# Moving the first layer norm's normalisation from the Vector engine to GpSimd, and splitting the attention-output gather into a sum stage and a divide stage with earlier PSUM release

A Trainium2 kernel in raw Bass, reviewed for correctness before it was run.

## The reference

~~~python
import numpy as np
import jax
import jax.numpy as jnp
def _softmax(x, axis=-1):
    return jax.nn.softmax(x, axis=axis)
def _gelu(x):
    return jax.nn.gelu(x, approximate=True)
def _silu(x):
    return jax.nn.silu(x)
def _sigmoid(x):
    return jax.nn.sigmoid(x)
def _layernorm(x, axis=-1, eps=1e-05):
    m = jnp.mean(x, axis=axis, keepdims=True)
    v = jnp.var(x, axis=axis, keepdims=True)
    return (x - m) / jnp.sqrt(v + eps)
def _scatter_add(tgt, idx, src, axis=0):
    return tgt.at[idx].add(src)
def _segment_sum(src, seg, n):
    return jax.ops.segment_sum(src, seg, n)
kernel_name = 'mk_xattn_ffn_d1_seqx_r4_062af2'
def setup_inputs(seed: int=0):
    np.random.seed(seed)
    _w = jnp.asarray
    def _rec_inputs():
        import jax
        import jax.numpy as jnp
        _rk = jax.random.key(seed)
        x = -0.0002928 + 1 * jax.random.normal(jax.random.fold_in(_rk, 1), (2, 1024, 256), jnp.float32)
        _lenS = 1024 - jax.random.randint(jax.random.fold_in(_rk, 7), (2,), 0, max(1, 1024 // 4) + 1, jnp.int32)
        _lenS2 = 77 - jax.random.randint(jax.random.fold_in(_rk, 8), (2,), 0, max(1, 77 // 4) + 1, jnp.int32)
        _ctx_1024P = jax.random.normal(jax.random.fold_in(_rk, 11), (2, 16, 256), jnp.float32)
        _ctx_1024c = jax.random.dirichlet(jax.random.fold_in(_rk, 511), 0.3 * jnp.ones((16,), jnp.float32), (2, 77))
        _ctx_1024t = jnp.einsum('bsk,bkd->bsd', _ctx_1024c, _ctx_1024P)
        _ctx_1024t = _ctx_1024t * jax.lax.rsqrt(jnp.mean(jnp.square(_ctx_1024t)) + 1e-12) * 0.953939
        ctx_1024 = -1.39393e-06 + 0.999914 * (_ctx_1024t + 0.3 * jax.random.normal(jax.random.fold_in(_rk, 611), (2, 77, 256), jnp.float32))
        _validS = jnp.arange(1024)[None, :] < _lenS[:, None]
        _validS2 = jnp.arange(77)[None, :] < _lenS2[:, None]
        _causal = jnp.tril(jnp.ones((1024, 1024), dtype=bool))
        mask_1x1xSxS2_ik0 = jnp.where(jnp.broadcast_to(_validS2[0:1, None, None, :], (1, 1, 1024, 77)), 0, 1).astype(jnp.int32)
        return (x, ctx_1024, mask_1x1xSxS2_ik0)
    x, ctx_1024, mask_1x1xSxS2_ik0 = _rec_inputs()
    def _L0_xattn_setup():
        import jax, jax.numpy as jnp
        import numpy as np
        B, L, E, H = (2, 512, 256, 16)
        Dh = E // H
        key = jax.random.key(seed)
        ks = jax.random.split(key, 12)
        s = 0.02
        inp = {'x_q': jax.random.normal(ks[0], (B, L, E), jnp.float32), 'x_k': jax.random.normal(ks[1], (B, L, E), jnp.float32), 'x_v': jax.random.normal(ks[2], (B, L, E), jnp.float32), 'mask': jnp.tril(jnp.ones((L, L), jnp.int32))[None, None], 'Wq': jax.random.normal(ks[3], (E, E), jnp.float32) * s, 'bq': jnp.zeros((E,), jnp.float32), 'Wk': jax.random.normal(ks[4], (E, E), jnp.float32) * s, 'bk': jnp.zeros((E,), jnp.float32), 'Wv': jax.random.normal(ks[5], (E, E), jnp.float32) * s, 'bv': jnp.zeros((E,), jnp.float32), 'Wo': jax.random.normal(ks[6], (E, E), jnp.float32) * s, 'bo': jnp.zeros((E,), jnp.float32)}
        return inp
    _L0_xattn_all = _L0_xattn_setup()
    _L0_xattn_in = {k: v for k, v in _L0_xattn_all.items() if k in ('Wq', 'bq', 'Wk', 'bk', 'Wv', 'bv', 'Wo', 'bo')}
    del _L0_xattn_all
    def _L0_ffn_setup():
        import jax, jax.numpy as jnp
        import numpy as np
        B, S, D, H, E, K = (4, 512, 256, 1024, 8, 2)
        CAPACITY_FACTOR = 1.5
        C = int(CAPACITY_FACTOR * B * S * K / E)
        key = jax.random.key(seed)
        ks = jax.random.split(key, 6)
        x = jax.random.normal(ks[0], (B, S, D), dtype=jnp.float32)
        w_router = jax.random.normal(ks[1], (D, E), dtype=jnp.float32) * 0.02
        w1 = jax.random.normal(ks[2], (E, D, H), dtype=jnp.float32) * 0.02
        b1 = jnp.zeros((E, H), dtype=jnp.float32)
        w2 = jax.random.normal(ks[3], (E, H, D), dtype=jnp.float32) * 0.02
        b2 = jnp.zeros((E, D), dtype=jnp.float32)
        return {'x': x, 'w_router': w_router, 'w1': w1, 'b1': b1, 'w2': w2, 'b2': b2}
    _L0_ffn_all = _L0_ffn_setup()
    _L0_ffn_in = {k: v for k, v in _L0_ffn_all.items() if k in ('w_router', 'w1', 'b1', 'w2', 'b2')}
    del _L0_ffn_all
    return {'x': x, 'ctx_1024': ctx_1024, 'mask_1x1xSxS2_ik0': mask_1x1xSxS2_ik0, 'L0_xattn_Wq': _L0_xattn_in['Wq'], 'L0_xattn_bq': _L0_xattn_in['bq'], 'L0_xattn_Wk': _L0_xattn_in['Wk'], 'L0_xattn_bk': _L0_xattn_in['bk'], 'L0_xattn_Wv': _L0_xattn_in['Wv'], 'L0_xattn_bv': _L0_xattn_in['bv'], 'L0_xattn_Wo': _L0_xattn_in['Wo'], 'L0_xattn_bo': _L0_xattn_in['bo'], 'L0_ffn_w_router': _L0_ffn_in['w_router'], 'L0_ffn_w1': _L0_ffn_in['w1'], 'L0_ffn_b1': _L0_ffn_in['b1'], 'L0_ffn_w2': _L0_ffn_in['w2'], 'L0_ffn_b2': _L0_ffn_in['b2']}
def reference(x, ctx_1024, mask_1x1xSxS2_ik0, L0_xattn_Wq, L0_xattn_bq, L0_xattn_Wk, L0_xattn_bk, L0_xattn_Wv, L0_xattn_bv, L0_xattn_Wo, L0_xattn_bo, L0_ffn_w_router, L0_ffn_w1, L0_ffn_b1, L0_ffn_w2, L0_ffn_b2):
    import jax
    import jax.numpy as jnp
    def _L0_xattn_ref(x_q, x_k, x_v, mask, Wq, bq, Wk, bk, Wv, bv, Wo, bo):
        import jax, jax.numpy as jnp
        import numpy as np
        B, L, E, H = (2, 512, 256, 16)
        Dh = E // H
        N, Lq, _ = x_q.shape
        Lk = x_k.shape[1]
        q = (x_q @ Wq.T + bq).reshape(N, Lq, H, Dh).transpose(0, 2, 1, 3)
        k = (x_k @ Wk.T + bk).reshape(N, Lk, H, Dh).transpose(0, 2, 1, 3)
        v = (x_v @ Wv.T + bv).reshape(N, Lk, H, Dh).transpose(0, 2, 1, 3)
        scores = jnp.einsum('bhqd,bhkd->bhqk', q, k) / jnp.sqrt(jnp.float32(Dh))
        scores = jnp.where(mask == 0, jnp.float32(-1000000000.0), scores)
        attn = jax.nn.softmax(scores, axis=-1)
        out = jnp.einsum('bhqk,bhkd->bhqd', attn, v)
        out = out.transpose(0, 2, 1, 3).reshape(N, Lq, E)
        return out @ Wo.T + bo
    def _L0_ffn_ref(x, w_router, w1, b1, w2, b2):
        import jax, jax.numpy as jnp
        import numpy as np
        B, S, D, H, E, K = (4, 512, 256, 1024, 8, 2)
        CAPACITY_FACTOR = 1.5
        C = int(CAPACITY_FACTOR * B * S * K / E)
        Bs, Ss, Ds = x.shape
        N = Bs * Ss
        xf = x.reshape(N, Ds)
        logits = xf @ w_router
        probs = jax.nn.softmax(logits, axis=-1)
        gate, eidx = jax.lax.top_k(probs, K)
        gate = gate / jnp.sum(gate, axis=-1, keepdims=True)
        oh = jax.nn.one_hot(eidx, E, dtype=jnp.float32)
        ohf = oh.reshape(N * K, E)
        pos = jnp.cumsum(ohf, axis=0) - 1.0
        posk = jnp.sum(pos * ohf, axis=-1).reshape(N, K).astype(jnp.int32)
        keep = posk < C
        gate = gate * keep.astype(gate.dtype)
        e_flat = eidx.reshape(-1)
        p_flat = jnp.where(keep, posk, 0).reshape(-1)
        contrib = (xf[:, None, :] * keep[..., None].astype(xf.dtype)).reshape(N * K, Ds)
        expert_in = jnp.zeros((E, C, Ds), dtype=xf.dtype).at[e_flat, p_flat].add(contrib)
        h = jax.nn.relu(jnp.einsum('ecd,edh->ech', expert_in, w1) + b1[:, None, :])
        expert_out = jnp.einsum('ech,eho->eco', h, w2) + b2[:, None, :]
        tok = expert_out[e_flat, p_flat].reshape(N, K, -1)
        y = jnp.sum(tok * gate[..., None], axis=1)
        return y.reshape(Bs, Ss, -1)
    x = x + _L0_xattn_ref(_layernorm(x, axis=-1), ctx_1024, ctx_1024, mask_1x1xSxS2_ik0, L0_xattn_Wq, L0_xattn_bq, L0_xattn_Wk, L0_xattn_bk, L0_xattn_Wv, L0_xattn_bv, L0_xattn_Wo, L0_xattn_bo)
    x = x + _L0_ffn_ref(_layernorm(x, axis=-1), L0_ffn_w_router, L0_ffn_w1, L0_ffn_b1, L0_ffn_w2, L0_ffn_b2)
    return x
_drawn_inputs = setup_inputs
def setup_inputs(seed=0):
    import zlib
    import numpy as np
    out = dict(_drawn_inputs(seed))
    spreads = {'L0_xattn_bq': (0.0, 0.8),
     'L0_xattn_bk': (0.0, 0.8),
     'L0_xattn_bv': (0.0, 0.1),
     'L0_xattn_bo': (0.0, 0.1),
     'L0_ffn_b1': (0.0, 0.1),
     'L0_ffn_b2': (0.0, 0.1)}
    factors = {'L0_xattn_Wq': 8.0, 'L0_xattn_Wk': 7.331}
    for name, (base, spread) in spreads.items():
        noise = np.random.default_rng([zlib.crc32(name.encode()), seed]).standard_normal(out[name].shape)
        drawn = base * np.exp(spread * noise) if base else spread * noise
        out[name] = jnp.asarray(drawn.astype(out[name].dtype))
    for name, factor in factors.items():
        out[name] = (out[name] * factor).astype(out[name].dtype)
    return out
~~~

## The kernel before

This version passed the check below.

Parts that the change does not touch are left out, as marked.

~~~python
from contextlib import ExitStack
import concourse.bass as bass
from concourse import mybir
ALU = mybir.AluOpType
ACT = mybir.ActivationFunctionType
AX = mybir.AxisListType
F32 = mybir.dt.float32
F32R = mybir.dt.float32r
F16 = mybir.dt.float16
BF16 = mybir.dt.bfloat16
I32 = mybir.dt.int32
U32 = mybir.dt.uint32
P = 128
NEG = -1.0e30
EPS = 1e-5
class Count:
    def __init__(self, reg, scale=1, offset=0):
        self.reg, self.scale, self.offset = reg, scale, offset
    def __add__(self, n):
        return Count(self.reg, self.scale, self.offset + n)
    def __sub__(self, n):
        return self + -n
# ... lines 23 to 25 left out
def at(n):
# ... lines 27 to 29 left out
    return v + n.offset if n.offset else v
def later(n, first):
    return not isinstance(n, int) or n > first
def at_most(n, top):
    return max(0, min(n, top)) if isinstance(n, int) else n
def xattn_moe_kernel(nc, x, ctx_in, mask, Wq, bq, Wk, bk, Wv, bv, Wo, bo, w_router, w1, b1, w2, b2, out):
    NB, SQ, D = x.shape
    NK = ctx_in.shape[1]
    NE, _, HID = w1.shape
    NH = 16
    DH = D // NH
    KT = D // P
    MT = HID // P
    NTOK = NB * SQ
    NT = NTOK // P
    TPB = SQ // P
    G = 2
    GT = G * P
    NM = NT // G
    MPB = TPB // G
    HK = P // DH
    HU = 4
    UPT = NH // HU
    UPM = G * UPT
    CAP = int(1.5 * NTOK * 2 / NE)
    CH = 256
    CPE = CAP // CH
    NCH = NE * CPE
    SLOTS = NE * CAP
    VW = 3 * DH + 1
    UC = HU * NK
    KC = HK * NK
# ... lines 62 to 64 left out
    xe = nc.dram_tensor("expert_in", (SLOTS + 2 * NTOK, D), F32, kind="Internal").ap()
    eo = nc.dram_tensor("expert_out", (SLOTS, D), F32, kind="Internal").ap()
    xe_v = xe[0:SLOTS, :].rearrange("(c t p) d -> p c t d", t=G, p=P)
    eo_v = eo.rearrange("(c t p) d -> p c t d", t=G, p=P)
    with ExitStack() as es:
        def sb(name, shape, dt=F32):
            return es.enter_context(nc.sbuf_tensor(name, shape, dt))
        def sem(name):
            return es.enter_context(nc.semaphore(name))
# ... lines 74 to 93 left out
        GR = 6
# ... lines 95 to 179 left out
        kbl = hl[:].rearrange("p a b -> p (a b)")[:, 0:NB * KT * KC].rearrange("p (b r c) -> p b r c", b=NB, r=KT)
        ps = es.enter_context(nc.psum_tensor("ps", [P, 8, 512], F32))
        SC, PT, PV, TR, QB, WB = 0, 2, 4, 5, 6, 7
        def bank(i, k):
            return ps[:, i, :].rearrange("p (a b) -> p a b", a=k)
        S = {n: sem(n) for n in (
            "const_ready", "const_step", "x_loaded", "w_loaded", "w2_loaded", "small_loaded", "b2_loaded", "bias_loaded", "kb_head", "kb_rest", "v_split", "mask_loaded",
            "pe_setup", "act_setup", "dve_setup", "mask_ready",
            "xT_ready", "q_ready", "sc_ready", "pt_ready", "pv_ready", "oT_ready", "wo_ready", "x2T_ready",
            "lg_ready", "pos_ready",
            "stat_step", "rstd_ready", "rstd2_ready", "xn_ready", "xT_split", "xT_rest", "q_split", "q_rest",
            "max_ready", "exp_ready",
            "pth_ready", "ptl_ready", "osum_ready", "o_done", "oT_split", "oT_rest",
            "xbo_ready", "x1_ready", "stat2_step", "xn2_ready", "x2T_copied",
            "lg_copied", "top_ready", "tix_ready", "route_step", "oh_ready", "run_ready", "slot_ready", "pick_ready",
            "sk_ready", "scattered", "zero_done", "rows_ready", "osum_part", "vpart_step",
            "wraw_loaded0", "wraw_loaded1", "w_head", "w_rest", "xc_loaded0", "xc_loaded1", "fxT_ready", "fxT_head", "fxT_rest",
            "h_ready", "h_relu", "h_head", "h_rest", "y_ready", "y_copied", "y_stored0", "y_stored1",
            "gate_step", "gate_exp", "gate_ready", "gidx_step", "gidx_ready", "lower_added", "fin_ready",
            "fin_stored0", "fin_stored1",
        )}
        S.update({"gath%d" % i: sem("gath%d" % i) for i in range(GR)})
        block = es.enter_context(nc.Block())
        def vpart(i):
            return vcat[:, :, :, i * DH:(i + 1) * DH]
        def vview(t_):
            return t_.rearrange("p (b h d) -> p b h d", b=NB, h=NH)
# ... lines 207 to 224 left out
        def _(sp):
# ... lines 226 to 236 left out
            for i in range(SLOTS // P // 8):
                sp.dma_start(xz[:, i * 8 * D:(i + 1) * 8 * D].rearrange("p (r d) -> p r d", d=D),
                             zrow[:].unsqueeze(1).to_broadcast([P, 8, D])).then_inc(S["zero_done"], 16)
            def load_weights(e, half):
                if later(e, 0):
# ... lines 242 to 281 left out
        def _(pool):
# ... lines 283 to 293 left out
            g.iota(iota_e[:], pattern=[[1, NE]], base=0, channel_multiplier=0, allow_small_or_imprecise_dtypes=True)
            g.iota(base_e[:], pattern=[[CAP, NE]], base=0, channel_multiplier=0, allow_small_or_imprecise_dtypes=True)
            g.iota(dump[:], pattern=[[P, NT], [NTOK, 2]], base=SLOTS, channel_multiplier=1,
                   allow_small_or_imprecise_dtypes=True).then_inc(S["const_step"], 1)
# ... lines 298 to 304 left out
            g.affine_select(out=blockh[:], in_=blockh[:], compare_op=ALU.is_ge, fill=0.0, base=0,
                            pattern=[[-DH, HK]], channel_multiplier=1).then_inc(S["const_step"], 1)
            pool.wait_ge(S["const_step"], 2)
            g.affine_select(out=blockh[:], in_=blockh[:], compare_op=ALU.is_ge, fill=0.0, base=DH - 1,
                            pattern=[[DH, HK]], channel_multiplier=-1).then_inc(S["const_ready"], 1)
            def inverse_std(m_, r_, tag, done, n):
                pool.wait_ge(S[tag], at(2 * G * (n + 1)))
                wait_apart(pool)
                g.tensor_scalar(r_[:], m_[:, :, 1], EPS, None, ALU.add).then_inc(S[done], 1)
                pool.wait_ge(S[done], at(2 * n + 1))
                wait_apart(pool)
                g.tensor_tensor(r_[:], r_[:], mhalf[:], ALU.pow).then_inc(S[done], 1)
            inverse_std(mv, rstd, "stat_step", "rstd_ready", 0)
            def blocks(b):
                for r in range(KT):
                    ins = g.tensor_tensor(kbl[:, b, r, :].rearrange("p (h k) -> p h k", h=HK),
                                          ktl[:, r, b * NK:(b + 1) * NK].unsqueeze(1).to_broadcast([P, HK, NK]),
                                          blockh[:].unsqueeze(2).to_broadcast([P, HK, NK]), ALU.mult)
                ins.then_inc(S["kb_rest"], 1)
            pool.wait_ge(S["dve_setup"], 4)
            blocks(0)
            inverse_std(mv, rstd, "stat_step", "rstd_ready", 1)
            pool.wait_ge(S["vpart_step"], 1)
            for b in range(NB):
                ins = g.tensor_tensor(vview(vrest[:, 0, :])[:, b], vview(vf)[:, b], vpart(0)[:, b], ALU.subtract)
            ins.then_inc(S["vpart_step"], 1)
            pool.wait_ge(S["vpart_step"], 3)
            for b in range(NB):
                ins = g.tensor_tensor(vview(vrest[:, 1, :])[:, b], vview(vrest[:, 0, :])[:, b], vpart(1)[:, b], ALU.subtract)
            ins.then_inc(S["vpart_step"], 1)
            blocks(1)
            pool.wait_ge(S["zero_done"], at(16 * (SLOTS // P // 8)))
            def body(m):
                units, qn, pre, tail, slots = parts(m)
                if pre:
                    inverse_std(mv, rstd, "stat_step", "rstd_ready", m + 2)
                if tail:
                    n = m - 1
                    if later(n, 0):
                        pool.wait_ge(S["x1_ready"], at(n))
                        wait_apart(pool)
                    else:
                        pool.wait_ge(S["small_loaded"], at(16 * 3))
                    g.tensor_tensor(xbo[:], xs[:, bass.ds(at(n * G), G), :],
                                    bo_b[:].unsqueeze(1).to_broadcast([P, G, D]), ALU.add).then_inc(S["xbo_ready"], 1)
                if slots:
                    n = m - 2
                    base = n * 10
                    pool.wait_ge(S["oh_ready"], at(2 * (n + 1)))
                    wait_apart(pool)
                    g.tensor_tensor(run[:, 0, :], run[:, 1, :], ohs[:, 1, :], ALU.add).then_inc(S["route_step"], 1)
                    pool.wait_ge(S["route_step"], at(base + 1))
                    wait_apart(pool)
                    g.tensor_tensor(ohs[:], oh[:, :, 0, :], oh[:, :, 1, :], ALU.add).then_inc(S["route_step"], 1)
                    pool.wait_ge(S["route_step"], at(base + 2))
                    wait_apart(pool)
                    g.tensor_tensor(run[:, 1, :], run[:, 0, :], ohs[:, 0, :], ALU.add).then_inc(S["run_ready"], 1)
                    g.tensor_scalar(eb[:], ek[:], float(CAP), None, ALU.mult).then_inc(S["route_step"], 1)
                if slots:
                    pool.wait_ge(S["slot_ready"], at(n + 1))
                    wait_apart(pool)
                    for t in range(G):
                        g.tensor_tensor(pick[:, t], oh[:, t], slotv[:, t, :].unsqueeze(1).to_broadcast([P, 2, NE]),
                                        ALU.mult).then_inc(S["pick_ready"], 1)
                if tail:
                    inverse_std(mv2, rstd2, "stat2_step", "rstd2_ready", m - 1)
                if slots:
                    pool.wait_ge(S["sk_ready"], at(n + 1))
                    pool.wait_ge(S["route_step"], at(base + 3))
                    wait_apart(pool)
                    g.tensor_tensor(pos[:], sk[:], eb[:], ALU.subtract).then_inc(S["route_step"], 1)
                    pool.wait_ge(S["route_step"], at(base + 4))
                    wait_apart(pool)
                    g.tensor_scalar(kp[:], pos[:], float(CAP), None, ALU.is_lt).then_inc(S["route_step"], 1)
                    g.tensor_tensor(t1[:], sk[:], dump[:, bass.ds(at(n * G), G), :], ALU.subtract).then_inc(S["route_step"], 1)
                    pool.wait_ge(S["route_step"], at(base + 6))
                    wait_apart(pool)
                    g.tensor_tensor(t1[:], t1[:], kp[:], ALU.mult)
                    g.tensor_tensor(t2[:], pos[:], kp[:], ALU.mult)
                    g.tensor_copy(keep[:, bass.ds(at(n * G), G), :], kp[:]).then_inc(S["route_step"], 1)
                    pool.wait_ge(S["route_step"], at(base + 7))
                    wait_apart(pool)
                    g.tensor_tensor(t1[:], t1[:], dump[:, bass.ds(at(n * G), G), :], ALU.add).then_inc(S["route_step"], 1)
                    g.tensor_tensor(gslot[:, bass.ds(at(n * G), G), :], t2[:], eb[:], ALU.add).then_inc(S["route_step"], 1)
                    pool.wait_ge(S["route_step"], at(base + 9))
                    wait_apart(pool)
# ... lines 391 to 401 left out
            def rest(e, par):
                for half in range(2):
# ... lines 404 to 406 left out
                    g.tensor_tensor(wl[:, par, hs], wraw[:, hs], wh[:, par, hs].bitcast(F32),
                                    ALU.subtract).then_inc(S["w_rest"], 1)
            macro_loop(pool, body)
            rest(1, 1)
# ... lines 411 to 433 left out
        def _(act):
            a = nc.scalar
            act.dma_start(xs[:, 0:2], x_v[:, 0:2]).then_inc(S["x_loaded"], 16)
            nb1 = NE * MT
            act.dma_start(brow[nb1:nb1 + KT, :], bq.rearrange("(m p) -> m p", p=P)).then_inc(S["bias_loaded"], 16)
# ... lines 439 to 441 left out
            act.wait_ge(S["x_loaded"], 16)
            act.dma_start(xs[:, 2:NT], x_v[:, 2:NT]).then_inc(S["x_loaded"], 16)
            act.wait_ge(S["pe_setup"], 1)
            a.activation(wqh.rearrange("p k d -> p (k d)"), ps[:, 0, :], ACT.Copy).then_inc(S["act_setup"], 1)
# ... lines 446 to 449 left out
            def split_xT(m):
                act.wait_ge(S["xT_ready"], at(m + 1))
                if later(m, 0):
                    act.wait_ge(S["q_ready"], at(m))
                a.activation(xTh[:, 0, :], ps[:, TR, :], ACT.Copy).then_inc(S["xT_split"], 1)
            def split_q(m, t):
                act.wait_ge(S["q_ready"], at(m + 1))
                if later(m, 0):
                    act.wait_ge(S["sc_ready"], at(UPM * (m - 1) + UPT * (t + 1)))
                if t == 1:
                    act.wait_ge(S["q_rest"], at(2 * m + 1))
# ... lines 461 to 473 left out
            def split_oT(m, t):
# ... lines 475 to 478 left out
                a.activation(o3[:, :, t * P:(t + 1) * P], bank(TR, KT)[:, :, t * P:(t + 1) * P],
                             ACT.Copy).then_inc(S["oT_split"], 1)
            def head_pt(u, par):
                act.wait_ge(S["pt_ready"], at(u + 1))
                if later(u, 1):
                    act.wait_ge(S["pv_ready"], at(u - 1))
                a.activation(pth[:, par, :], ps[0:NK, PT + par, :], ACT.Copy).then_inc(S["pth_ready"], 1)
            split_xT(0)
            act.wait_ge(S["pe_setup"], 5)
# ... lines 488 to 493 left out
            act.wait_ge(S["pe_setup"], 8)
            a.activation(woh.rearrange("p k d -> p (k d)"), ps[:, WB, :], ACT.Copy).then_inc(S["act_setup"], 1)
            act.wait_ge(S["dve_setup"], 5)
            a.activation(vpart(0), vview(vf), ACT.Copy).then_inc(S["vpart_step"], 1)
# ... lines 498 to 586 left out
        def _(dve):
# ... lines 588 to 590 left out
            for b in range(NB):
                ins = v.tensor_scalar(mb[:, b * TPB:(b + 1) * TPB, :], mraw, 0.0, NEG, ALU.is_equal, ALU.mult)
            ins.then_inc(S["mask_ready"], 1)
            def stats(src, s_, m_, tag, n):
                for t in range(G):
                    v.bn_stats(s_[:, t, :], src(t)).then_inc(S[tag], 1)
                for t in range(G):
                    dve.wait_ge(S[tag], at(n * (2 * G) + 1 + t))
                    wait_apart(dve)
                    v.bn_aggr(m_[:, t, :], s_[:, t, :]).then_inc(S[tag], 1)
            def stats1(m):
                if isinstance(m, int):
                    dve.wait_ge(S["x_loaded"], 16 if m == 0 else 32)
                stats(lambda t: xs[:, at(m * G + t), :], st, mv, "stat_step", m)
            def norm1(m):
                dve.wait_ge(S["rstd_ready"], at(2 * (m + 1)))
                if later(m, 0):
                    dve.wait_ge(S["xT_ready"], at(m))
                for t in range(G):
                    v.tensor_scalar(xn[:, t, :], xs[:, at(m * G + t), :], mv[:, t, 0:1], rstd[:, t:t + 1],
                                    ALU.subtract, ALU.mult).then_inc(S["xn_ready"], 1)
            def rest_xT(m):
                dve.wait_ge(S["xT_split"], at(m + 1))
                if later(m, 0):
                    dve.wait_ge(S["q_ready"], at(m))
                v.tensor_tensor(xTl[:, 0, :], ps[:, TR, :], xTh[:, 0, :].bitcast(F32),
                                ALU.subtract).then_inc(S["xT_rest"], 1)
            def rest_q(m, t):
                dve.wait_ge(S["q_split"], at(2 * m + t + 1))
                ts = slice(t * P, (t + 1) * P)
                for r in range(KT):
                    ins = v.scalar_tensor_tensor(out=ql[:, r, ts], in0=bank(QB, KT)[:, r, ts],
                                                 scalar=bcol[:, nb1 + r:nb1 + r + 1], in1=qh[:, r, ts].bitcast(F32),
                                                 op0=ALU.add, op1=ALU.subtract)
                ins.then_inc(S["q_rest"], 1)
            def maximum(u, par):
                dve.wait_ge(S["sc_ready"], at(u + 1))
                v.tensor_reduce(nmx[:, par, :], ps[:, SC + par, 0:UC].rearrange("p (h k) -> p h k", k=NK), AX.X,
                                ALU.max, negate=True).then_inc(S["max_ready"], 1)
            def rest_oT(m, t):
                dve.wait_ge(S["oT_split"], at(2 * m + t + 1))
                ts = slice(t * P, (t + 1) * P)
                v.tensor_tensor(oTl.rearrange("p (k c) -> p k c", k=KT)[:, :, ts], bank(TR, KT)[:, :, ts],
                                oTh.bitcast(F32).rearrange("p (k c) -> p k c", k=KT)[:, :, ts],
                                ALU.subtract).then_inc(S["oT_rest"], 1)
            def rest_pt(u, par):
                dve.wait_ge(S["pth_ready"], at(u + 1))
                v.tensor_tensor(ptl[:, par, :], ps[0:NK, PT + par, :], pth[:, par, :],
                                ALU.subtract).then_inc(S["ptl_ready"], 1)
            def gather_o(m, j):
                u = UPM * m + j
                dve.wait_ge(S["pv_ready"], at(u + 1))
                if later(u, 0):
                    dve.wait_ge(S["o_done"], at(u))
                pv = ps[:, PV, 0:HU * VW].rearrange("p (h c) -> p h c", h=HU)
                v.tensor_reduce(osum[:].rearrange("p (h d) -> p h d", h=HU),
                                pv[:, :, 0:3 * DH].rearrange("p h (s d) -> p h d s", s=3), AX.X,
                                ALU.add).then_inc(S["osum_part"], 1)
                v.reciprocal(rinv[:], pv[:, :, 3 * DH]).then_inc(S["osum_ready"], 1)
                dve.wait_ge(S["osum_part"], at(u + 1))
                dve.wait_ge(S["osum_ready"], at(u + 1))
                if j % UPT == 0 and later(m, 0):
                    dve.wait_ge(S["oT_ready"], at(2 * m - 1 + j // UPT))
                t, quarter = j // UPT, j % UPT
                v.tensor_tensor(o[:, t, quarter * HU * DH:(quarter + 1) * HU * DH].rearrange("p (h d) -> p h d", h=HU),
                                osum[:].rearrange("p (h d) -> p h d", h=HU),
                                rinv[:].unsqueeze(2).to_broadcast([P, HU, DH]), ALU.mult).then_inc(S["o_done"], 1)
            stats1(0)
            norm1(0)
            dve.wait_ge(S["act_setup"], 1)
            v.tensor_tensor(wql.rearrange("p k d -> p (k d)"), ps[:, 0, :],
                            wqh.rearrange("p k d -> p (k d)").bitcast(F32), ALU.subtract).then_inc(S["dve_setup"], 1)
            rest_xT(0)
            dve.wait_ge(S["pe_setup"], 4)
            dve.wait_ge(S["act_setup"], 4)
            for r in range(KT):
                ins = v.tensor_scalar(ktf[:, r, :], ps[:, 1, r * NB * NK:(r + 1) * NB * NK],
                                      bcol[:, nb1 + KT + r:nb1 + KT + r + 1], DH ** -0.5, ALU.add, ALU.mult)
            ins.then_inc(S["dve_setup"], 1)
            dve.wait_ge(S["dve_setup"], 2)
            v.tensor_copy(kth[:], ktf[:]).then_inc(S["dve_setup"], 1)
            dve.wait_ge(S["dve_setup"], 3)
            v.tensor_tensor(ktl[:], ktf[:], kth[:].bitcast(F32), ALU.subtract).then_inc(S["dve_setup"], 1)
            dve.wait_ge(S["const_ready"], 2)
            def blocks(b):
                for r in range(KT):
                    ins = v.tensor_tensor(kbh[:, b, r, :].rearrange("p (h k) -> p h k", h=HK),
                                          kth[:, r, b * NK:(b + 1) * NK].bitcast(F32).unsqueeze(1).to_broadcast([P, HK, NK]),
                                          blockh[:].unsqueeze(2).to_broadcast([P, HK, NK]), ALU.mult)
                ins.then_inc(S["kb_head"], 1)
            blocks(0)
            rest_q(0, 0)
            rest_q(0, 1)
            dve.wait_ge(S["pe_setup"], 7)
            dve.wait_ge(S["small_loaded"], at(16 * 3))
            v.tensor_tensor(vf.rearrange("p (b d) -> p b d", b=NB), ps[0:NK, 3, :].rearrange("p (b d) -> p b d", b=NB),
                            bv_b[:].unsqueeze(1).to_broadcast([NK, NB, D]), ALU.add).then_inc(S["dve_setup"], 1)
            stats1(1)
            maximum(0, 0)
            dve.wait_ge(S["act_setup"], 6)
            v.tensor_tensor(wol.rearrange("p k d -> p (k d)"), ps[:, WB, :],
                            woh.rearrange("p k d -> p (k d)").bitcast(F32), ALU.subtract).then_inc(S["dve_setup"], 1)
            maximum(1, 1)
            norm1(1)
            blocks(1)
            def body(m):
                units, qn, pre, tail, slots = parts(m)
                for j in range(UPM):
                    u = UPM * m + j
                    if units and (qn or j < UPM - 2):
                        maximum(u + 2, j % 2)
                    if units:
                        rest_pt(u, j % 2)
                    if j == 2 and qn:
                        rest_xT(m + 1)
                    if j == 4 and tail:
                        rest_oT(m - 1, 1)
                    if j == 7 and units:
                        rest_oT(m, 0)
                    if j == 0 and tail:
                        gather_o(m - 1, UPM - 1)
                    if units and j > 0:
                        gather_o(m, j - 1)
                    if j == 0 and pre:
                        stats1(m + 2)
                    if j == 2 and slots:
                        n = m - 2
                        dve.wait_ge(S["lg_ready"], at(n + 1))
                        v.tensor_copy(lg[:], ps[:, QB, 0:G * NE].rearrange("p (t e) -> p t e", t=G)).then_inc(S["lg_copied"], 1)
                        dve.wait_ge(S["lg_copied"], at(n + 1))
                        wait_apart(dve)
                        for t in range(G):
                            v.max(top[:, t, :], lg[:, t, :]).then_inc(S["top_ready"], 1)
                        dve.wait_ge(S["top_ready"], at(2 * (n + 1)))
                        v.tensor_copy(top2[:, bass.ds(at(n * G), G), :], top[:, :, 0:2])
                        for t in range(G):
                            ins = v.max_index(tix[:, t, :], top[:, t, :], lg[:, t, :])
                        ins.then_inc(S["tix_ready"], 1)
                        dve.wait_ge(S["tix_ready"], at(2 * n + 1))
                        v.tensor_copy(ek[:], tix[:, :, 0:2]).then_inc(S["tix_ready"], 1)
                        dve.wait_ge(S["tix_ready"], at(2 * n + 2))
                        for t in range(G):
                            v.tensor_tensor(oh[:, t], ek[:, t, :].unsqueeze(2).to_broadcast([P, 2, NE]),
                                            iota_e[:].unsqueeze(1).to_broadcast([P, 2, NE]),
                                            ALU.is_equal).then_inc(S["oh_ready"], 1)
                    if j == 4 and slots:
                        n = m - 2
                        dve.wait_ge(S["pos_ready"], at(n + 1))
                        v.tensor_tensor(slotv[:], ps[:, WB, 0:G * NE].rearrange("p (t e) -> p t e", t=G),
                                        base_e[:].unsqueeze(1).to_broadcast([P, G, NE]), ALU.add).then_inc(S["slot_ready"], 1)
                    if j == 4 and qn:
                        rest_q(m + 1, 0)
                    if j == 5 and tail:
                        n = m - 1
                        dve.wait_ge(S["wo_ready"], at(m))
                        dve.wait_ge(S["xbo_ready"], at(m))
                        v.tensor_tensor(xs[:, bass.ds(at(n * G), G), :], bank(WB, G), xbo[:], ALU.add).then_inc(S["x1_ready"], 1)
                        dve.wait_ge(S["x1_ready"], at(m))
                        wait_apart(dve)
                        stats(lambda t: xs[:, at(n * G + t), :], st2, mv2, "stat2_step", n)
                    if j == 6 and slots:
                        n = m - 2
                        dve.wait_ge(S["pick_ready"], at(2 * (n + 1)))
                        v.tensor_reduce(sk[:], pick[:], AX.X, ALU.add).then_inc(S["sk_ready"], 1)
                    if j == 3 and pre:
                        norm1(m + 2)
                    if j == 7 and tail:
                        n = m - 1
                        dve.wait_ge(S["rstd2_ready"], at(2 * m))
                        if later(n, 0):
                            dve.wait_ge(S["rows_ready"], at(n))
                            dve.wait_ge(S["x2T_ready"], at(n))
                        for t in range(G):
                            v.tensor_scalar(xn2[:, t, :], xs[:, at(n * G + t), :], mv2[:, t, 0:1],
                                            rstd2[:, t:t + 1], ALU.subtract, ALU.mult).then_inc(S["xn2_ready"], 1)
                    if j == 7 and qn:
                        rest_q(m + 1, 1)
            macro_loop(dve, body)
            dve.wait_ge(S["route_step"], at(10 * NM))
            v.tensor_tensor(gd[:], top2[:, :, 1], top2[:, :, 0], ALU.subtract).then_inc(S["gate_step"], 1)
            def gates():
                dve.wait_ge(S["gate_exp"], 1)
# ... lines 773 to 775 left out
                v.tensor_tensor(gidx[:, :, 1], gslot[:, :, 0], gslot[:, :, 1], ALU.max).then_inc(S["gidx_ready"], 1)
                v.tensor_scalar(g1[:], ge[:], 1.0, None, ALU.add).then_inc(S["gate_step"], 1)
                dve.wait_ge(S["gate_step"], 2)
                v.reciprocal(g1[:], g1[:]).then_inc(S["gate_step"], 1)
                dve.wait_ge(S["gate_step"], 3)
                v.tensor_tensor(ge[:], ge[:], g1[:], ALU.mult).then_inc(S["gate_step"], 1)
                dve.wait_ge(S["gate_step"], 4)
                v.tensor_tensor(gw[:, :, 0], g1[:], keep[:, :, 0], ALU.mult)
                v.tensor_tensor(gw[:, :, 1], ge[:], keep[:, :, 1], ALU.mult).then_inc(S["gate_step"], 1)
                dve.wait_ge(S["gate_step"], 5)
                v.tensor_tensor(gx[:, :, 0], gw[:, :, 1], swap[:], ALU.mult)
                v.tensor_tensor(gx[:, :, 1], gw[:, :, 0], swap[:], ALU.mult)
                v.tensor_tensor(gate[:], gw[:], noswap[:].unsqueeze(2).to_broadcast([P, NT, 2]),
                                ALU.mult).then_inc(S["gate_step"], 1)
                dve.wait_ge(S["gate_step"], 6)
                v.tensor_tensor(gate[:], gate[:], gx[:], ALU.add).then_inc(S["gate_ready"], 1)
            def gathered(i):
                dve.wait_ge(S["gath%d" % (i % GR)], 16 * (i // GR + 1))
            def add_lower(first, end):
                for t in range(first, end):
                    gathered(t)
                    v.scalar_tensor_tensor(out=xs[:, t, :], in0=ga[:, t % GR, :], scalar=gate[:, t, 0:1],
                                           in1=xs[:, t, :], op0=ALU.mult, op1=ALU.add).then_inc(S["lower_added"], 1)
            def ffn_xT(c, par):
                dve.wait_ge(S["fxT_head"], at(c + 1))
                v.tensor_tensor(xTl[:, par, :], ps[:, 6, :], xTh[:, par, :].bitcast(F32),
                                ALU.subtract).then_inc(S["fxT_rest"], 1)
            def ffn_h(c, par):
                for i in range(MT // 2):
                    dve.wait_ge(S["h_head"], at(c * (MT // 2) + i + 1))
                    v.tensor_tensor(hl[:, par, 2 * i * CH:2 * (i + 1) * CH], hf[:, i % 2, :],
                                    hh[:, par, 2 * i * CH:2 * (i + 1) * CH].bitcast(F32),
                                    ALU.subtract).then_inc(S["h_rest"], 1)
            def ffn_y(e, c, par, half):
                dve.wait_ge(S["y_ready"], at(c + 1))
                if later(c, 1):
                    dve.wait_ge(S["y_stored%d" % par], at(half * 16))
                v.tensor_tensor(yb[:, par], ps[:, 4 + par, :].rearrange("p (t d) -> p t d", t=G),
                                b2_b[:, at(e), :].unsqueeze(1).to_broadcast([P, G, D]), ALU.add).then_inc(S["y_copied"], 1)
            ffn_xT(0, 0)
            ffn_h(0, 0)
# ... lines 817 to 839 left out
            for t in range(NT):
# ... lines 841 to 843 left out
                v.scalar_tensor_tensor(out=fin[:, t % 2, :], in0=ga[:, (NT + t) % GR, :], scalar=gate[:, t, 1:2],
                                       in1=xs[:, t, :], op0=ALU.mult, op1=ALU.add).then_inc(S["fin_ready"], 1)
        @block.tensor
        def _(pe):
            T = nc.tensor
# ... lines 849 to 891 left out
            def turn_xn(m):
                pe.wait_ge(S["xn_ready"], at(2 * (m + 1)))
                if later(m, 1):
                    pe.wait_ge(S["oT_rest"], at(2 * m - 3))
                if later(m, 2):
                    pe.wait_ge(S["x2T_copied"], at(m - 2))
                turn_macro(lambda t: xn[:, t, :], "xT_ready")
            def turn_o(m, t):
                pe.wait_ge(S["o_done"], at(UPM * m + UPT * (t + 1)))
                for k in range(KT):
                    ins = T.transpose(ps[:, TR, k * GT + t * P:k * GT + (t + 1) * P], o[:, t, k * P:(k + 1) * P], identf[:])
# ... lines 903 to 916 left out
            def scores(m, j, par):
                t, quarter = j // UPT, j % UPT
                r, half = quarter * HU // HK, quarter % (HK // HU)
                if j % UPT == 0:
                    pe.wait_ge(S["q_rest"], at(2 * m + t + 1))
                if later(UPM * m + j, 1):
                    pe.wait_ge(S["exp_ready"], at(UPM * m + j - 1))
                ts = slice(t * P, (t + 1) * P)
                cs = slice(half * UC, (half + 1) * UC)
                b = batch_of(m)
                dst = ps[:, SC + par, 0:UC]
                T.matmul(dst, identb[:], mb[:, at(m * G + t), :].unsqueeze(1).to_broadcast([P, HU, NK]),
                         start=True, stop=False)
                mm3(dst, qh[:, r, ts], ql[:, r, ts], kbh[:, b, r, cs], kbl[:, b, r, cs],
                    False, True).then_inc(S["sc_ready"], 1)
            def turn_p(u, par):
                pe.wait_ge(S["exp_ready"], at(u + 1))
                if later(u, 1):
                    pe.wait_ge(S["ptl_ready"], at(u - 1))
                for h in range(HU):
                    ins = T.transpose(ps[0:NK, PT + par, h * P:(h + 1) * P], pb[:, par, h * NK:(h + 1) * NK], identf[:])
                ins.then_inc(S["pt_ready"], 1)
            def times_v(m, j, par):
                u = UPM * m + j
                pe.wait_ge(S["ptl_ready"], at(u + 1))
                if later(u, 0):
                    pe.wait_ge(S["o_done"], at(u))
                b = batch_of(m)
                for h in range(HU):
                    dst = ps[:, PV, h * VW:(h + 1) * VW]
                    rhs = vcat[:, b, (j % UPT) * HU + h, :]
                    T.matmul(dst, pth[:, par, h * P:(h + 1) * P], rhs, start=True, stop=False)
                    ins = T.matmul(dst, ptl[:, par, h * P:(h + 1) * P], rhs, start=False, stop=True)
                ins.then_inc(S["pv_ready"], 1)
            project_k()
            turn_xn(0)
            bias_rows()
            pe.wait_ge(S["w2_loaded"], at(16 * 2))
            turn_weight(2, 3)
            pe.wait_ge(S["dve_setup"], 1)
            project_q(0)
            project_v()
            turn_weight(3, WB)
            pe.wait_ge(S["kb_head"], 1)
            pe.wait_ge(S["kb_rest"], 1)
# ... lines 962 to 964 left out
            def body(m):
                units, qn, pre, tail, slots = parts(m)
                for j in range(UPM):
# ... lines 968 to 974 left out
                    if j == 0 and slots:
                        pe.wait_ge(S["xn2_ready"], at(2 * (m - 1)))
                        pe.wait_ge(S["oT_rest"], at(at_most(2 * m - 1, 2 * NM)))
                        turn_macro(lambda t: xn2[:, t, :], "x2T_ready")
                    if j == 1 and qn:
# ... lines 980 to 997 left out
                    if j == 4 and slots:
# ... lines 999 to 1001 left out
                        for t in range(G):
                            dst = ps[:, WB, t * NE:(t + 1) * NE]
                            T.matmul(dst, before[:], ohs[:, t, :], start=True, stop=False)
                            ins = T.matmul(dst, onesb[:], run[:, t, :], start=False, stop=True)
                        ins.then_inc(S["pos_ready"], 1)
                    if j == 5 and tail:
                        pe.wait_ge(S["oT_rest"], at(2 * m))
                        if slots:
                            pe.wait_ge(S["slot_ready"], at(m - 1))
                        for t in range(G):
                            for k in range(KT):
# ... lines 1013 to 1016 left out
                    if j == 6 and units:
                        if later(m, 0):
                            pe.wait_ge(S["oT_rest"], at(2 * m))
                        turn_o(m, 0)
                    if j == 0 and tail:
# ... lines 1022 to 1085 left out
_INS = ["x", "ctx_1024", "mask_1x1xSxS2_ik0", "L0_xattn_Wq", "L0_xattn_bq", "L0_xattn_Wk", "L0_xattn_bk",
        "L0_xattn_Wv", "L0_xattn_bv", "L0_xattn_Wo", "L0_xattn_bo", "L0_ffn_w_router", "L0_ffn_w1", "L0_ffn_b1",
        "L0_ffn_w2", "L0_ffn_b2"]
def kernel(**inputs):
# ... lines 1090 to 1094 left out
    for name in _INS:
        a = np.ascontiguousarray(inputs[name])
        arrays[f"in_{name}"] = a
        args.append(nc.dram_tensor(f"in_{name}", a.shape, mybir.dt.from_np(a.dtype), kind="ExternalInput").ap())
    out = nc.dram_tensor("out_0", inputs["x"].shape, F32, kind="ExternalOutput").ap()
# ... lines 1100 to 1103 left out
~~~

## The change

The change takes work off the Vector engine in the attention phase. `norm1` now runs on GpSimd as a broadcast subtract and a broadcast multiply, right after GpSimd computes the inverse deviation. The old `gather_o` becomes `sum_o`, which empties the PV bank, and `divide_o`, which scales into `o`; other ready Vector work is placed between them. TensorE may then start the next `times_v` as soon as the bank has been read, by waiting on `osum_part` instead of `o_done`.

~~~diff
--- before.py
+++ after.py
@@ -188,9 +188,9 @@
             "xT_ready", "q_ready", "sc_ready", "pt_ready", "pv_ready", "oT_ready", "wo_ready", "x2T_ready",
             "lg_ready", "pos_ready",
             "stat_step", "rstd_ready", "rstd2_ready", "xn_ready", "xT_split", "xT_rest", "q_split", "q_rest",
             "max_ready", "exp_ready",
-            "pth_ready", "ptl_ready", "osum_ready", "o_done", "oT_split", "oT_rest",
+            "pth_ready", "ptl_ready", "o_done", "oT_split", "oT_rest",
             "xbo_ready", "x1_ready", "stat2_step", "xn2_ready", "x2T_copied",
             "lg_copied", "top_ready", "tix_ready", "route_step", "oh_ready", "run_ready", "slot_ready", "pick_ready",
             "sk_ready", "scattered", "zero_done", "rows_ready", "osum_part", "vpart_step",
             "wraw_loaded0", "wraw_loaded1", "w_head", "w_rest", "xc_loaded0", "xc_loaded1", "fxT_ready", "fxT_head", "fxT_rest",
@@ -313,18 +313,30 @@
                 g.tensor_scalar(r_[:], m_[:, :, 1], EPS, None, ALU.add).then_inc(S[done], 1)
                 pool.wait_ge(S[done], at(2 * n + 1))
                 wait_apart(pool)
                 g.tensor_tensor(r_[:], r_[:], mhalf[:], ALU.pow).then_inc(S[done], 1)
-            inverse_std(mv, rstd, "stat_step", "rstd_ready", 0)
+            def norm1(m):
+                inverse_std(mv, rstd, "stat_step", "rstd_ready", m)
+                pool.wait_ge(S["rstd_ready"], at(2 * (m + 1)))
+                if later(m, 0):
+                    pool.wait_ge(S["xT_ready"], at(m))
+                wait_apart(pool)
+                g.tensor_tensor(xn[:], xs[:, bass.ds(at(m * G), G), :], mv[:, :, 0:1].to_broadcast([P, G, D]),
+                                ALU.subtract).then_inc(S["xn_ready"], 1)
+                pool.wait_ge(S["xn_ready"], at(2 * m + 1))
+                wait_apart(pool)
+                g.tensor_tensor(xn[:], xn[:], rstd[:].unsqueeze(2).to_broadcast([P, G, D]),
+                                ALU.mult).then_inc(S["xn_ready"], 1)
+            norm1(0)
             def blocks(b):
                 for r in range(KT):
                     ins = g.tensor_tensor(kbl[:, b, r, :].rearrange("p (h k) -> p h k", h=HK),
                                           ktl[:, r, b * NK:(b + 1) * NK].unsqueeze(1).to_broadcast([P, HK, NK]),
                                           blockh[:].unsqueeze(2).to_broadcast([P, HK, NK]), ALU.mult)
                 ins.then_inc(S["kb_rest"], 1)
             pool.wait_ge(S["dve_setup"], 4)
             blocks(0)
-            inverse_std(mv, rstd, "stat_step", "rstd_ready", 1)
+            norm1(1)
             pool.wait_ge(S["vpart_step"], 1)
             for b in range(NB):
                 ins = g.tensor_tensor(vview(vrest[:, 0, :])[:, b], vview(vf)[:, b], vpart(0)[:, b], ALU.subtract)
             ins.then_inc(S["vpart_step"], 1)
@@ -336,9 +348,9 @@
             pool.wait_ge(S["zero_done"], at(16 * (SLOTS // P // 8)))
             def body(m):
                 units, qn, pre, tail, slots = parts(m)
                 if pre:
-                    inverse_std(mv, rstd, "stat_step", "rstd_ready", m + 2)
+                    norm1(m + 2)
                 if tail:
                     n = m - 1
                     if later(n, 0):
                         pool.wait_ge(S["x1_ready"], at(n))
@@ -601,15 +613,8 @@
             def stats1(m):
                 if isinstance(m, int):
                     dve.wait_ge(S["x_loaded"], 16 if m == 0 else 32)
                 stats(lambda t: xs[:, at(m * G + t), :], st, mv, "stat_step", m)
-            def norm1(m):
-                dve.wait_ge(S["rstd_ready"], at(2 * (m + 1)))
-                if later(m, 0):
-                    dve.wait_ge(S["xT_ready"], at(m))
-                for t in range(G):
-                    v.tensor_scalar(xn[:, t, :], xs[:, at(m * G + t), :], mv[:, t, 0:1], rstd[:, t:t + 1],
-                                    ALU.subtract, ALU.mult).then_inc(S["xn_ready"], 1)
             def rest_xT(m):
                 dve.wait_ge(S["xT_split"], at(m + 1))
                 if later(m, 0):
                     dve.wait_ge(S["q_ready"], at(m))
@@ -636,28 +641,26 @@
             def rest_pt(u, par):
                 dve.wait_ge(S["pth_ready"], at(u + 1))
                 v.tensor_tensor(ptl[:, par, :], ps[0:NK, PT + par, :], pth[:, par, :],
                                 ALU.subtract).then_inc(S["ptl_ready"], 1)
-            def gather_o(m, j):
-                u = UPM * m + j
+            def sum_o(u):
                 dve.wait_ge(S["pv_ready"], at(u + 1))
                 if later(u, 0):
                     dve.wait_ge(S["o_done"], at(u))
                 pv = ps[:, PV, 0:HU * VW].rearrange("p (h c) -> p h c", h=HU)
                 v.tensor_reduce(osum[:].rearrange("p (h d) -> p h d", h=HU),
                                 pv[:, :, 0:3 * DH].rearrange("p h (s d) -> p h d s", s=3), AX.X,
                                 ALU.add).then_inc(S["osum_part"], 1)
-                v.reciprocal(rinv[:], pv[:, :, 3 * DH]).then_inc(S["osum_ready"], 1)
-                dve.wait_ge(S["osum_part"], at(u + 1))
-                dve.wait_ge(S["osum_ready"], at(u + 1))
+                v.reciprocal(rinv[:], pv[:, :, 3 * DH]).then_inc(S["osum_part"], 1)
+            def divide_o(m, j):
+                dve.wait_ge(S["osum_part"], at(2 * (UPM * m + j + 1)))
                 if j % UPT == 0 and later(m, 0):
                     dve.wait_ge(S["oT_ready"], at(2 * m - 1 + j // UPT))
                 t, quarter = j // UPT, j % UPT
                 v.tensor_tensor(o[:, t, quarter * HU * DH:(quarter + 1) * HU * DH].rearrange("p (h d) -> p h d", h=HU),
                                 osum[:].rearrange("p (h d) -> p h d", h=HU),
                                 rinv[:].unsqueeze(2).to_broadcast([P, HU, DH]), ALU.mult).then_inc(S["o_done"], 1)
             stats1(0)
-            norm1(0)
             dve.wait_ge(S["act_setup"], 1)
             v.tensor_tensor(wql.rearrange("p k d -> p (k d)"), ps[:, 0, :],
                             wqh.rearrange("p k d -> p (k d)").bitcast(F32), ALU.subtract).then_inc(S["dve_setup"], 1)
             rest_xT(0)
@@ -690,9 +693,8 @@
             dve.wait_ge(S["act_setup"], 6)
             v.tensor_tensor(wol.rearrange("p k d -> p (k d)"), ps[:, WB, :],
                             woh.rearrange("p k d -> p (k d)").bitcast(F32), ALU.subtract).then_inc(S["dve_setup"], 1)
             maximum(1, 1)
-            norm1(1)
             blocks(1)
             def body(m):
                 units, qn, pre, tail, slots = parts(m)
                 for j in range(UPM):
@@ -707,13 +709,28 @@
                         rest_oT(m - 1, 1)
                     if j == 7 and units:
                         rest_oT(m, 0)
                     if j == 0 and tail:
-                        gather_o(m - 1, UPM - 1)
+                        sum_o(u - 1)
                     if units and j > 0:
-                        gather_o(m, j - 1)
+                        sum_o(u - 1)
                     if j == 0 and pre:
                         stats1(m + 2)
+                    if j == 4 and qn:
+                        rest_q(m + 1, 0)
+                    if j == 4 and slots:
+                        n = m - 2
+                        dve.wait_ge(S["pos_ready"], at(n + 1))
+                        v.tensor_tensor(slotv[:], ps[:, WB, 0:G * NE].rearrange("p (t e) -> p t e", t=G),
+                                        base_e[:].unsqueeze(1).to_broadcast([P, G, NE]), ALU.add).then_inc(S["slot_ready"], 1)
+                    if j == 6 and slots:
+                        n = m - 2
+                        dve.wait_ge(S["pick_ready"], at(2 * (n + 1)))
+                        v.tensor_reduce(sk[:], pick[:], AX.X, ALU.add).then_inc(S["sk_ready"], 1)
+                    if j == 0 and tail:
+                        divide_o(m - 1, UPM - 1)
+                    if units and j > 0:
+                        divide_o(m, j - 1)
                     if j == 2 and slots:
                         n = m - 2
                         dve.wait_ge(S["lg_ready"], at(n + 1))
                         v.tensor_copy(lg[:], ps[:, QB, 0:G * NE].rearrange("p (t e) -> p t e", t=G)).then_inc(S["lg_copied"], 1)
@@ -732,29 +749,16 @@
                         for t in range(G):
                             v.tensor_tensor(oh[:, t], ek[:, t, :].unsqueeze(2).to_broadcast([P, 2, NE]),
                                             iota_e[:].unsqueeze(1).to_broadcast([P, 2, NE]),
                                             ALU.is_equal).then_inc(S["oh_ready"], 1)
-                    if j == 4 and slots:
-                        n = m - 2
-                        dve.wait_ge(S["pos_ready"], at(n + 1))
-                        v.tensor_tensor(slotv[:], ps[:, WB, 0:G * NE].rearrange("p (t e) -> p t e", t=G),
-                                        base_e[:].unsqueeze(1).to_broadcast([P, G, NE]), ALU.add).then_inc(S["slot_ready"], 1)
-                    if j == 4 and qn:
-                        rest_q(m + 1, 0)
                     if j == 5 and tail:
                         n = m - 1
                         dve.wait_ge(S["wo_ready"], at(m))
                         dve.wait_ge(S["xbo_ready"], at(m))
                         v.tensor_tensor(xs[:, bass.ds(at(n * G), G), :], bank(WB, G), xbo[:], ALU.add).then_inc(S["x1_ready"], 1)
                         dve.wait_ge(S["x1_ready"], at(m))
                         wait_apart(dve)
                         stats(lambda t: xs[:, at(n * G + t), :], st2, mv2, "stat2_step", n)
-                    if j == 6 and slots:
-                        n = m - 2
-                        dve.wait_ge(S["pick_ready"], at(2 * (n + 1)))
-                        v.tensor_reduce(sk[:], pick[:], AX.X, ALU.add).then_inc(S["sk_ready"], 1)
-                    if j == 3 and pre:
-                        norm1(m + 2)
                     if j == 7 and tail:
                         n = m - 1
                         dve.wait_ge(S["rstd2_ready"], at(2 * m))
                         if later(n, 0):
@@ -939,9 +943,9 @@
             def times_v(m, j, par):
                 u = UPM * m + j
                 pe.wait_ge(S["ptl_ready"], at(u + 1))
                 if later(u, 0):
-                    pe.wait_ge(S["o_done"], at(u))
+                    pe.wait_ge(S["osum_part"], at(2 * u))
                 b = batch_of(m)
                 for h in range(HU):
                     dst = ps[:, PV, h * VW:(h + 1) * VW]
                     rhs = vcat[:, b, (j % UPT) * HU + h, :]
~~~

## The check

The check is the build for the chip, then a run in the instruction-level simulator with its race detector on. The run must end, and the outputs must be finite and agree with the reference within bounds. The ways it can end:

A. it passes
B. a data race: two accesses to the same memory (SBUF, PSUM or DRAM) that nothing orders, a PSUM bank conflict among them
C. a semaphore race: a wait that different increments can meet, or an increment or clear that is not ordered with a wait and can change what the wait sees
D. deadlock or hang: instructions wait on each other for ever, whether the build finds the cycle, the simulator stops, or the run times out
E. NaN or inf turns up in an output or on the way
F. wrong values: finite, but they differ from the reference by more than the check allows
G. a read of memory that was never written or still holds another tile's data, or an access out of bounds
H. the build refuses the kernel: no space, an operand or instruction that the hardware rules do not allow, or a check of the builder such as low-precision accumulation
I. the chip stops the program with an error

## The review, before the run

Sizes: NM = 8 macros, G = 2, UPM = 8, UPT = 4. `parts` is not shown; it is taken as `units` for m < 8, `pre` for m + 2 < 8, `tail` from m = 1 and `slots` from m = 2.

**`mv`, the riskiest buffer.** The Vector engine writes it in `stats1` (`v.bn_aggr`). GpSimd reads it twice in `norm1`: column 1 in `inverse_std`, column 0 in the subtract. There is one copy for all macros.
- Before, the Vector engine's own `norm1(m)` waited on `rstd_ready` and read the mean itself. Every later `stats1` therefore followed both reads.
- Now `stats1` waits only on `x_loaded` and its own `stat_step`. Nothing tells it directly that GpSimd has finished, so each trip needs an indirect chain.
- `stats1(1)` is safe: it follows `rest_xT(0)`, which needs `xT_ready` 1 and so `xn_ready` 2.
- `stats1(2)`, in body(0) j = 0, against `norm1(1)`: probably ordered. stays as it stands; GpSimd does the `vpart_step` subtracts after `norm1(1)`. The exact wait is not shown.
- `stats1(3)`, in body(1) j = 0, against `norm1(2)`, which GpSimd issues in body(0): no chain found.
  - GpSimd's body(0) has no tail or slots, so the only signal after those reads is `xn_ready` 5 and 6 (plus `rstd_ready`, which only GpSimd now waits on).
  - Its consumer is `turn_xn(2)`. That needs `x2T_copied`, so it sits after the j = 0 `x2T` turn, apparently under `if j == 1 and qn`. The Vector engine learns of it only after j = 0.
  - Before `stats1(3)` the Vector engine waits for `sc_ready` 11, `pth_ready` 9 and `pv_ready` 8. None requires `xn_ready` 6.
  - GpSimd's next outside signals after `xn_ready` 6 come in `norm1(3)`, which itself waits for `stats1(3)`; `xbo_ready` 1 comes after it.
- `stats1(m+2)` for m ≥ 2 is safe: body(m-1) j = 5 waits `xbo_ready` ≥ m-1, which GpSimd raises after `norm1(m+1)`.

So one write-after-read on `mv` between two engines rests on timing alone. Several units of work separate the accesses, so values would probably be right, but a detector that follows semaphores should report it.

**`xn`.** Subtract waits `xT_ready` ≥ m, multiply waits `xn_ready` ≥ 2m+1, and `turn_xn` waits 2(m+1). Two increments per macro, as before. Safe.

**`rstd`.** Only GpSimd touches it now. The read-after-write is covered by `rstd_ready` ≥ 2(m+1). Reuse is in order on one engine and each core keeps to its own partitions.

**`xs`.** GpSimd has the load ordered through `stat_step`. The Vector engine's later write of the same macro follows through attention.

**PV bank.** The reduce and reciprocal each add 1 to `osum_part`. `times_v(u)` waits 2u, so both reads of unit u-1 are complete. `divide_o` waits 2(u+1). Only the Vector engine increments it.

**`osum`, `rinv`, `o`.** `sum_o(u)` waits `o_done` ≥ u. `divide_o` keeps the `oT_ready` wait. `turn_o` still waits `o_done`. At j = 0, `u - 1` equals UPM·(m-1)+7, which is correct.

**TR bank.** `turn_xn(1)` has no `oT_rest` wait, but `stat_step` 8 follows `rest_xT(0)` on the Vector engine. Safe.

**Deadlock.** GpSimd's wait for `xT_ready` ≥ m+2 needs TensorE body(m) j = 1, which needs from GpSimd only work that it issues before `norm1(m+2)`. Moving `slotv`, `rest_q` and `sk` ahead of `divide_o` makes no cycle: the position matmul at j = 4 and `pick` do not depend on that divide, and `turn_o(m, 0)` comes at j = 6.

**Shapes and numerics.** `mv[:, :, 0:1]` and `rstd[:].unsqueeze(2)` broadcast to [P, G, D] like existing operands. No GpSimd operand is in PSUM. Subtract then multiply in fp32 matches the former two-op instruction. `osum_ready` has no remaining visible use.

Least trusted place: `stats(lambda t: xs[:, at(m * G + t), :], st, mv, "stat_step", m)` on the Vector engine, with its reader now on GpSimd.

A 0.18, B 0.70, C 0.03, D 0.03, E 0.01, F 0.02, G 0.01, H 0.02, I 0.00

Forecast: B

## The result

The version failed with a data race.

~~~text
RaceCondition: Single-core race (core 0)
WRITE(mv) without proper synchronization with prior op READ(mv) which is Pool instruction #40, but this WRITE is only synchronized with Pool instructions through #37.
Prior Instruction I-305 :  PL TensorScalarPtr out=[dt.float32@rstd_set:[[2, 128], [1, 2]]] in=[dt.float32@mv_set+1:[[4, 128], [2, 2]], 0.00001] op0=AluOpType.add reverse0=False op1=AluOpType.bypass reverse1=False apply_transpose=False is_tensor_scalar_addr=False is_scalar_tensor_tensor=False is_tensor_tensor_scan=False negate_second_output=False  update:S[rstd_ready]++1
Current Instruction I-2456 : DVE BNStatsAggregate out=[dt.float32@mv_set:[[4, 128], [1, 2]]] in=[dt.float32@st_set:[[12, 128], [1, 6]]]  update:S[stat_step]++1
~~~

## The repair

A later version passed the same check. Against the failing version:

~~~diff
--- before.py
+++ after.py
@@ -309,22 +309,22 @@
                             pattern=[[DH, HK]], channel_multiplier=-1).then_inc(S["const_ready"], 1)
             def inverse_std(m_, r_, tag, done, n):
                 pool.wait_ge(S[tag], at(2 * G * (n + 1)))
                 wait_apart(pool)
                 g.tensor_scalar(r_[:], m_[:, :, 1], EPS, None, ALU.add).then_inc(S[done], 1)
                 pool.wait_ge(S[done], at(2 * n + 1))
                 wait_apart(pool)
                 g.tensor_tensor(r_[:], r_[:], mhalf[:], ALU.pow).then_inc(S[done], 1)
             def norm1(m):
+                if later(m, 0):
+                    pool.wait_ge(S["xT_ready"], at(m))
                 inverse_std(mv, rstd, "stat_step", "rstd_ready", m)
                 pool.wait_ge(S["rstd_ready"], at(2 * (m + 1)))
-                if later(m, 0):
-                    pool.wait_ge(S["xT_ready"], at(m))
                 wait_apart(pool)
                 g.tensor_tensor(xn[:], xs[:, bass.ds(at(m * G), G), :], mv[:, :, 0:1].to_broadcast([P, G, D]),
                                 ALU.subtract).then_inc(S["xn_ready"], 1)
                 pool.wait_ge(S["xn_ready"], at(2 * m + 1))
                 wait_apart(pool)
                 g.tensor_tensor(xn[:], xn[:], rstd[:].unsqueeze(2).to_broadcast([P, G, D]),
                                 ALU.mult).then_inc(S["xn_ready"], 1)
             norm1(0)
             def blocks(b):
@@ -607,18 +607,21 @@
                 for t in range(G):
                     v.bn_stats(s_[:, t, :], src(t)).then_inc(S[tag], 1)
                 for t in range(G):
                     dve.wait_ge(S[tag], at(n * (2 * G) + 1 + t))
                     wait_apart(dve)
                     v.bn_aggr(m_[:, t, :], s_[:, t, :]).then_inc(S[tag], 1)
             def stats1(m):
                 if isinstance(m, int):
                     dve.wait_ge(S["x_loaded"], 16 if m == 0 else 32)
+                if later(m, 0):
+                    dve.wait_ge(S["xn_ready"], at(2 * m - 1))
+                    wait_apart(dve)
                 stats(lambda t: xs[:, at(m * G + t), :], st, mv, "stat_step", m)
             def rest_xT(m):
                 dve.wait_ge(S["xT_split"], at(m + 1))
                 if later(m, 0):
                     dve.wait_ge(S["q_ready"], at(m))
                 v.tensor_tensor(xTl[:, 0, :], ps[:, TR, :], xTh[:, 0, :].bitcast(F32),
                                 ALU.subtract).then_inc(S["xT_rest"], 1)
             def rest_q(m, t):
                 dve.wait_ge(S["q_split"], at(2 * m + t + 1))
~~~

## Which parts matter

Each of these was run through the same check:

- only the part of the repair at lines 318 to 321 (from `inverse_std(mv, rstd, "stat_step", "rstd_ready", m)`) of the failing version: failed with a data race, as before
- only the part of the repair at lines 616 to 616 (from `stats(lambda t: xs[:, at(m * G + t), :], st, mv, "stat_step", m)`) of the failing version: failed with a data race ("RaceCondition: Single-core race (core 0) / WRITE(rstd) without proper synchronization with prior op READ(rstd) which is Pool instruction #43, but this WRITE is only synchronized with Pool instructions through #42. / Prior Instruction I-315 :  PL TensorTensor out=[dt.float32@xn_set:[[512, 128], [1, 512]]] in=[dt.float32@xn_set:[[512, 128], [1, 512]], dt.float32@rstd_set:[[2, 128], [1, 2], [0, 256]]] op=AluOpType.mult  update:S[xn_ready]++1")

## Why

**The fault.** `mv` has one copy for all macros. The Vector engine writes it in `stats`:

`v.bn_aggr(m_[:, t, :], s_[:, t, :]).then_inc(S[tag], 1)`

With the change every reader is on GpSimd: `inverse_std`, which was there before, reads column 1, and the subtract, which moved, reads `mv[:, :, 0:1]`. Before, the Vector engine's own `norm1` waited on `rstd_ready` and read the mean itself. Each later `stats1` therefore followed both reads. After the change, `stats1` waits only on `x_loaded` and its own `stat_step`, so nothing tells it directly that GpSimd has finished, and each trip needs an indirect chain.

**Which trip.**
- The two messages give GpSimd's add as #40 and its multiply as #43. One `norm1` is four operations, so they are add #40, power #41, subtract #42 and multiply #43, with waits not counted.
- Just before `norm1(2)`, GpSimd issues `blocks(1)`, which is KT = 2 instructions (#38, #39). Before that comes the second `vrest` subtract, NB = 2 instructions (#36, #37).
- #37 raises `vpart_step`. TensorE needs the split V for `pv_ready`, on which the Vector engine waits. That fits "only synchronized with Pool instructions through #37".
- `norm1(1)` does not fit. There #39 would be the end of `blocks(0)`, which raises `kb_rest`. The Vector engine knows that increment through `sc_ready`.

So the pair is `norm1(2)`, issued in body(0), and `stats1(3)`, issued in body(1) at j = 0. GpSimd's only outward signals from `norm1(2)` are `xn_ready` 5 and 6, since `rstd_ready` is now waited on only by GpSimd. No Vector wait before the write requires either; the printed wait that follows `xn_ready` 6 through `xT_ready` 3 is in `rest_xT(2)`, at j = 2 of body(1), after the write.

**A second race, hidden behind the first.** `rstd` also has one copy. The multiply of one `norm1` reads it, and the add of the next writes it. Previously the Vector engine was the reader, and the next `stat_step` followed that read. Now no wait before the add of `norm1(3)` leads back to the multiply of `norm1(2)`. The existing `xT_ready` wait stood after `inverse_std`, so it protected only `xn`. In the failing version `mv` is reported first, because the add waits for the very `stats1` that races.

**The repair.**
- The Vector part adds `dve.wait_ge(S["xn_ready"], at(2 * m - 1))` to `stats1`. For m = 3 that is 5, the subtract of `norm1(2)`, which is the last read of `mv`. This is real ordering and cures the `mv` race. Alone it fails on `rstd`: the multiply #43 is unordered, and the order reaches only #42, exactly the subtract that was waited for.
- The GpSimd part moves the `xT_ready` ≥ m wait ahead of `inverse_std`. `turn_xn(m-1)` raises that value after waiting for `xn_ready` 2m, which is the multiply. The next write of `rstd` is then ordered. Alone it fails as before, because it does not order the Vector engine's write.

The runs show that both parts are needed. The `wait_apart(dve)` beside the new wait was not tried apart.

**What has nothing to do with it.** The `sum_o`/`divide_o` split, the `osum_part` counts and the reordered Vector work are untouched by the repair, and the repaired version passes with them.

**What stays open.** TensorE's exact wait on the split V lies in lines left out. The printed part of the second message does not show the writer of `rstd`. By the count it is the add of `norm1(3)`.

## On a chip

The `mv` race can do harm on a chip: the architecture page of the Trainium skill says engines run independently and that unsynchronised access to the same memory is a real hazard. If GpSimd is so late that `stats1(3)` writes first, for instance because of its `zero_done` wait, macro 2 could be normalised with statistics of macro 3, though no run shows that it happens. For `rstd` no harm is shown, since by the GPSIMD page each core works on its own 16 partitions and both accesses are GpSimd's.

## The review in hindsight

The forecast was right, and so was the place. The deciding step was asking, for each `stats1`, which wait carries GpSimd's reads back to the Vector engine. It found for "`stats1(3)`, in body(1) j = 0, against `norm1(2)`" that there was "no chain found". The count from the tool messages gives the same pair.

Some steps were weaker. On `rstd` it wrote "Reuse is in order on one engine and each core keeps to its own partitions." The run of the Vector part alone shows that the check does not accept program order there. The code showed the missing path: no wait before the add of `norm1(3)` leads back to the `xn_ready` of the multiply of `norm1(2)`, and `xT_ready` was waited for only afterwards.

It also said that `turn_xn(2)` "needs `x2T_copied`". That wait stands under `later(m, 2)`, which is false for m = 2. The conclusion does not depend on it.

The remark that "values would probably be right" left out GpSimd's `zero_done` wait, which can delay `norm1(2)`.

## What to carry to other kernels

When a reader moves to another engine, list every single-copy buffer it reads and find the wait that now holds back the next writer. Check the small operands (`mv`, `rstd`) as well as the large output, and check that a kept wait stands before the first write it must protect. As the `rstd` run shows, a GpSimd write that follows a GpSimd read of the same buffer can need a semaphore path for this race detector too. A checker that stops at the first race can hide a second, so trace each buffer on its own.
